# A change to a kernel

A Trainium2 kernel in raw Bass. Each change is traced through the code before it is run; then its result is given, and at the end why.

## The inputs

The reference program's inputs, by name, type and shape:

~~~text
x: float32 [16, 256, 512]
ctx_1024: float32 [16, 256, 512]
g_xattn: float32 [1]
g_ffn: float32 [1]
L0_xattn_igate_w: float32 [8, 1536]
L0_xattn_igate_b: float32 [8]
L0_xattn_fgate_w: float32 [8, 1536]
L0_xattn_fgate_b: float32 [8]
L0_xattn_ln_scale: float32 [512]
L0_ffn_router_w: float32 [16, 512]
L0_ffn_expert_gate: float32 [16, 512, 256]
L0_ffn_expert_up: float32 [16, 512, 256]
L0_ffn_expert_down: float32 [16, 256, 512]
L0_ffn_shared_gate: float32 [512, 512]
L0_ffn_shared_up: float32 [512, 512]
L0_ffn_shared_down: float32 [512, 512]
~~~

## The kernel

This version passes the check below. Parts that the changes do not touch are left out, as marked.

~~~python
from contextlib import ExitStack
import concourse.bass as bass
from concourse import mybir
F32 = mybir.dt.float32
F32R = mybir.dt.float32r
BF16 = mybir.dt.bfloat16
I32 = mybir.dt.int32
U32 = mybir.dt.uint32
ALU = mybir.AluOpType
ACT = mybir.ActivationFunctionType
AX_X = mybir.AxisListType.X
P = 128
B, S, D = 16, 256, 512
NH, DH = 8, 64
E, I = 16, 256
IS = 512
PARTS = ((0, 0), (0, 1), (1, 0))
FG = 32
TOPK = 2
T = B * S
ST = S // P
NT = T // P
DC = D // P
# ... lines 24 to 27 left out
QK_SCALE = DH ** -0.5
# ... lines 29 to 39 left out
PIECE = 512
RAW = 3
TRI = S + P
VW = DH + 1
# ... lines 44 to 47 left out
    def __init__(self, sem, per=1, start=0):
        self.sem, self.per, self.start = sem, per, start
    def upto(self, n, k=None):
        value = n * self.per + (self.per if k is None else k)
        if isinstance(value, int) and value <= 0:
            return 0
        return value + self.start
class Item:
    def __init__(self, i, offset):
        self.i, self.offset = i, offset
        self.n = i * 2 + offset
        self.half = i + offset // 2
        self.par = offset % 2
    def __add__(self, k):
        return Item(self.i, self.offset + k)
class Tile:
    def __init__(self, i, offset):
        self.i, self.offset = i, offset
        self.n = i * 8 + offset
        self.half = i * 4 + offset // 2
        self.lap4 = i * 2 + offset // 4
        self.lap8 = i + offset // 8
        self.par, self.four, self.eight = offset % 2, offset % 4, offset % 8
    def __add__(self, k):
        return Tile(self.i, self.offset + k)
def flamingo_kernel(nc, x, ctx_in, g_xattn, g_ffn, igate_w, igate_b, fgate_w, fgate_b, ln_scale,
# ... lines 74 to 84 left out
    with ExitStack() as stack:
# ... lines 86 to 89 left out
        bank = [stack.enter_context(nc.psum_tensor(f"bank{n}", [P, 512], F32)) for n in range(8)]
        TP, SM, MB, QK, HO, FF = bank[0], bank[1], bank[2:4], bank[4:6], bank[6], bank[7]
        GU = [FF, TP, FF, FF]
        row_columns = SM[:, 0:ST * (FG + NH)].rearrange("p (j n) -> p j n", j=ST)
        ident = sb("ident", [P, P])
        identb = sb("identb", [P, P], BF16)
# ... lines 96 to 98 left out
        mask_b = sb("mask_b", [P, P], BF16)
        head_sel = sb("head_sel", [P, NH, P], BF16)
# ... lines 101 to 117 left out
        area = [sb("area0", [P, EW]), sb("area1", [P, 2 * ST * NH * VW + 4 * TRI])]
        assert 2 * DC * S + ST * D == EW
# ... lines 120 to 123 left out
        xnT = area[0][:, 0:2 * DC * S].rearrange("p (a c s) -> p a c s", a=2, c=DC)
        ctxT = sb("ctxT", [P, 2, DC, S])
# ... lines 126 to 129 left out
        gates = sb("gates", [FG + NH, S])
        f_row = sb("f_row", [FG + NH, S])
        cum_row = f_row[0:NH, :]
        key_max_rest = sb("key_max_rest", [2 * FG + NH, S])
        key_max = key_max_rest[0:FG + NH, :]
        max_rest = key_max_rest[2 * FG:2 * FG + NH, :]
        logit_row = sb("logit_row", [E, S])
        key_log = sb("key_log", [P, 2, ST, NH])
        max_row = sb("max_row", [NH, S])
        max_mid = sb("max_mid", [2 * FG + NH, S], BF16)[2 * FG:2 * FG + NH, :]
        max_parts = sb("max_parts", [P, 2, S], BF16)
# ... lines 141 to 148 left out
        heads = area[0][:, 2 * DC * S:EW].rearrange("p (j d) -> p j d", j=ST)
# ... lines 150 to 158 left out
        rows = x2n[0:E].rearrange("p a j d -> p (a j) d")
        gate_rows, router_rows = rows[:, 0:3, :].rearrange("p a d -> p (a d)"), rows[:, 3, :]
        x2nT = sb("x2nT", [P, 2, DC, S], F32R)
# ... lines 162 to 177 left out
        silu_t = sb("silu_t", [P, S])
        sh_act = sb("sh_act", [P, 2, S])
        sh_actT = sb("sh_actT", [P, 2, SC, S], F32R)
# ... lines 181 to 203 left out
        act_t, act_g, act_a = (ctxT[:, :, k, :] for k in range(3))
# ... lines 205 to 222 left out
        h_rstd_made = event("h_rstd_made")
# ... lines 224 to 239 left out
        qk_made = event("qk_made", NH)
        max_spread = event("max_spread", NH)
        decay_made = event("decay_made", NH)
        c_made = event("c_made", NH)
        pv_made = event("pv_made", NH)
        norm_step = event("norm_step", 4 * NH // 2)
        heads_made = event("heads_made", NH // 2)
        post_step = event("post_step", 5 * ST)
        x2_made = event("x2_made", ST)
# ... lines 249 to 317 left out
        def _(sp):
# ... lines 319 to 324 left out
            def load_piece(e, k):
                to = raw[:, k % RAW, :]
                if k < DC:
                    for at, of in ((0, expert_gate), (I, expert_up)):
                        src = of[bass.ds(e, 1), k * P:(k + 1) * P, :].rearrange("a p i -> (a p) i")
                        sp.dma_start(to[:, at:at + I], src).then_inc(raw_in[k % RAW].sem, 16)
                else:
                    src = expert_down[bass.ds(e, 1), (k - DC) * P:(k - DC + 1) * P, :].rearrange("a p i -> (a p) i")
                    for at in (0, I):
                        sp.dma_start(to[:, at:at + I], src[:, at:at + I]).then_inc(raw_in[k % RAW].sem, 16)
# ... lines 335 to 346 left out
            def store_normed(b):
                sp.wait_ge(x2n_made.sem, x2n_made.upto(b.n))
                apart(sp)
                sp.wait_ge(normed_out[b.par].sem, normed_out[b.par].upto(b.half - 1))
# ... lines 351 to 353 left out
            def store_base(b):
                sp.wait_ge(base_made.sem, base_made.upto(b.n))
                apart(sp)
                sp.wait_ge(base_stored[b.par].sem, base_stored[b.par].upto(b.half - 1))
# ... lines 358 to 360 left out
            def step(t, more=True, x_more=True, pieces=True, first=False, last=False, route=True, rest=True):
                C, G, H = t + 3, t + -1, t + -2
                e = None if last else t.n + 1
                e_next = None if last else (0 if first == "end" else t.n + 2)
                if pieces:
                    for k in range(3):
                        next_piece(t, k, e, 0 if last else e_next)
# ... lines 368 to 373 left out
                if x_more:
                    sp.wait_ge(x_in[C.par].sem, x_in[C.par].upto(C.half - 1))
                    apart(sp)
                    if not isinstance(C.n, int) or C.n >= BASE:
                        sp.wait_ge(base_stored[C.par].sem, base_stored[C.par].upto(C.half - BASE // 2))
# ... lines 379 to 409 left out
            step(Item(0, B - 1), more=False, x_more=False, last=True)
# ... lines 411 to 454 left out
        def _(pool):
# ... lines 456 to 473 left out
            def other_constants():
                const(g.memset(identb[:], 0.0))
# ... lines 476 to 478 left out
                const(g.memset(mask_b[:], 0.0))
                const(g.memset(head_sel[:], 0.0))
                const(g.memset(v_aug[:], 1.0))
                const(g.memset(taken[:], 0.0))
                const(g.memset(max_parts[:], 0.0))
# ... lines 484 to 488 left out
                select(identb[:], 1.0, ALU.not_equal, 0, 1, [[-1, P]])
                select(before_b[:], 0.0, ALU.is_gt, 0, -1, [[1, P]])
                select(mask_b[:], MASK, ALU.is_ge, 0, -1, [[1, P]])
                for part in range(3):
                    select(head_sel[:], 1.0, ALU.not_equal, -32 * part, 1, [[-1, NH], [0, P]])
# ... lines 494 to 501 left out
            def values(b):
                pool.wait_ge(c_in[b.par].sem, c_in[b.par].upto(b.half))
                pool.wait_ge(pv_made.sem, pv_made.upto(b.n - 2))
                apart(pool)
                g.tensor_copy(v_aug[:, b.par, :, :, 0:DH],
# ... lines 507 to 527 left out
            def x2_stats(b):
                rstd(b, x2_var_made, x2_var, x2_rstd, x2_rstd_made)
# ... lines 530 to 534 left out
            def split_shared():
                for k in range(3):
# ... lines 537 to 540 left out
                    whole = slice(k * DC * D, (k + 1) * DC * D)
# ... lines 542 to 550 left out
            def piece(t, k):
                pool.wait_ge(piece_hi.sem, piece_hi.upto(t.n, k + 1))
                apart(pool)
                at = slice(k * PIECE, (k + 1) * PIECE)
                g.tensor_tensor(split[:, 1, at], raw[:, k % RAW, :], split[:, 0, at], ALU.subtract
                                ).then_inc(piece_lo.sem, 1)
# ... lines 557 to 561 left out
            def step(t, ahead=True, front=True, attend=True, route=True, rest=True):
                N, F, A, G, H = t + 2, t + 1, t, t + -1, t + -2
                if rest:
                    keep(H, 1)
                if attend:
                    piece(A, 0)
                if route:
                    h_stats(G)
                if attend:
                    piece(A, 1)
# ... lines 572 to 577 left out
                if attend:
                    piece(A, 2)
                if route:
                    x2_stats(G)
                if front:
                    values(F)
                if attend:
                    piece(A, 3)
                if rest and route:
                    scatter(H)
                if attend:
                    piece(A, 4)
                if route:
                    keep(G, 0)
                if attend:
                    piece(A, 5)
            def drain(G, H):
                keep(H, 1)
                h_stats(G)
                x2_stats(G)
# ... lines 598 to 614 left out
            step(Item(0, B - 1), ahead=False, front=False)
            drain(Item(0, B - 1), Item(0, B - 2))
            pad_rows()
            step(Item(0, B + 1), ahead=False, front=False, attend=False, route=False)
# ... lines 619 to 658 left out
        def _(act):
# ... lines 660 to 679 left out
            def turn_ctx(b, j):
                act.wait_ge(ctx_turned.sem, ctx_turned.upto(b.n, j + 1))
                act.wait_ge(qk_made.sem, qk_made.upto(b.n - 2))
                turn_out(j, ctxT[:, b.par]).then_inc(ctxT_made.sem, 1)
            def turn_x(b, j):
                act.wait_ge(xn_turned.sem, xn_turned.upto(b.n, j + 1))
                turn_out(j, xnT[:, b.par]).then_inc(xnT_made.sem, 1)
            def turn(b, j):
                act.wait_ge(x2_turned.sem, x2_turned.upto(b.n, j + 1))
                act.wait_ge(sh_made.sem, sh_made.upto(b.n - 1))
                turn_out(j, x2nT[:, 0]).then_inc(x2nT_made.sem, 1)
            def log_gates(b):
                act.wait_ge(f_abs_made.sem, f_abs_made.upto(b.n))
                s.activation(f_row[FG:, :], f_row[FG:, :], ACT.Exp, scale=-1.0).then_inc(f_exp_made.sem, 1)
                act.wait_ge(f_exp_made.sem, f_exp_made.upto(b.n))
                s.activation(f_row[FG:, :], f_row[FG:, :], ACT.Ln, bias=1.0).then_inc(f_ln_made.sem, 1)
# ... lines 696 to 699 left out
                             ).then_inc(floor_made.sem, 1)
            def head(b, h):
                act.wait_ge(key_made.sem, key_made.upto(b.n))
                act.wait_ge(max_spread.sem, max_spread.upto(b.n, h + 1))
                act.wait_ge(c_made.sem, c_made.upto(b.n, h - 1))
                k = h % 2
                s.activation(decay[:, k, 0:S], MB[k][:, 0:S], ACT.Exp,
                             bias=key_log[:, b.par, 0, h:h + 1], scale=-1.0)
                s.activation(decay[:, k, S:TRI], MB[k][:, S:TRI], ACT.Exp,
                             bias=key_log[:, b.par, 1, h:h + 1], scale=-1.0).then_inc(decay_made.sem, 1)
            def top(b):
                act.wait_ge(gap_made.sem, gap_made.upto(b.n))
                s.activation(gap_exp[:, :], gap[:, :], ACT.Exp).then_inc(gap_exp_made.sem, 1)
            def shared(b, m):
                act.wait_ge(sh_made.sem, sh_made.upto(b.n, m + 1))
                act.wait_ge(sh_silu_made.sem, sh_silu_made.upto(b.n, m))
                s.activation(silu_t[:, :], GU[m][:, 0:S], ACT.Tanh, scale=0.5).then_inc(sh_tanh_made.sem, 1)
            def keep(b, m):
                act.wait_ge(sh_act_made.sem, sh_act_made.upto(b.n, m + 1))
                act.wait_ge(sh_down_made.sem, sh_down_made.upto(b.n - 1))
                s.copy(sh_actT[:, 0, m, :], sh_act[:, m % 2, :]).then_inc(sh_hi_made.sem, 1)
            def piece(t, k):
                act.wait_ge(raw_in[k % RAW].sem, raw_in[k % RAW].upto(t.n * 2 + k // RAW))
                apart(act)
                if isinstance(t.n, int) and t.n == 0:
                    act.wait_ge(shared_in.sem, shared_in.upto(2))
                else:
                    act.wait_ge(piece_out[k].sem, piece_out[k].upto(t.n - 1))
                    apart(act)
                s.copy(split[:, 0, k * PIECE:(k + 1) * PIECE], raw[:, k % RAW, :]).then_inc(piece_hi.sem, 1)
            def pad_rows():
                act.wait_ge(pads_made.sem, pads_made.upto(0))
                for e in range(E // 2, 3 * E // 4):
                    row = act.value_load(pad_tab[0:1, e:e + 1], min_val=0, max_val=DUMP - P)
                    act.dma_start(routed[bass.ds(row, P), :], pad_meta[:, :]).then_inc(padded.sem, 16)
            def step(t, front=True, attend=True, route=True, rest=True):
# ... lines 736 to 785 stand in the diff
                    shared(G, 1)
                if front:
                    columns(F)
            def drain(G, H):
                keep(H, 1)
                shared(H, 2)
                keep(H, 2)
                top(H)
                shared(H, 3)
                keep(H, 3)
                turn(G, 0)
                turn(G, 1)
                top(G)
                shared(G, 0)
                keep(G, 0)
                shared(G, 1)
            step(Item(0, -1), attend=False, route=False, rest=False)
            step(Item(0, 0), route=False, rest=False)
            step(Item(0, 1), rest=False)
            step(Item(0, 2))
            with act.Fori(0, (B - 6) // 2) as i:
                step(Item(i, 3))
                step(Item(i, 4))
            step(Item(0, B - 3))
            step(Item(0, B - 2))
            step(Item(0, B - 1), front=False)
            drain(Item(0, B - 1), Item(0, B - 2))
            pad_rows()
            step(Item(0, B + 1), front=False, attend=False, route=False)
            def copy_x(t):
                act.wait_ge(xt_turned.sem, xt_turned.upto(t.n))
                s.copy(xtT[:, 0, t.par, :], bank[t.par][:, :]).then_inc(xtT_made.sem, 1)
            def tanh_gate(t):
                act.wait_ge(gu_made.sem, gu_made.upto(t.n))
                s.activation(act_t[:, t.par, :], bank[2 + t.par][:, 0:I], ACT.Tanh, scale=0.5
# ... lines 821 to 853 left out
        def _(pe):
            mm, tr = nc.tensor.matmul, nc.tensor.transpose
# ... lines 856 to 859 left out
            for c in range(DC):
                last = tr(SM[:, (3 * DC + c) * 16:(3 * DC + c + 1) * 16],
                          router_rows[:, c * P:(c + 1) * P], ident[0:E, 0:E])
            last.then_inc(wT_made.sem, 1)
            pe.wait_ge(wT_copied.sem, 7)
            def turn_tile(src):
                for c in range(DC):
                    last = tr(TP[:, c * P:(c + 1) * P], src[:, c * P:(c + 1) * P], ident[:, :])
                return last
            def turn(b, j, front):
                pe.wait_ge(x2n_made.sem, x2n_made.upto(b.n, j + 1))
                pe.wait_ge(x2lo_made.sem, x2lo_made.upto(b.n, j))
                if front:
                    pe.wait_ge(xnT_made.sem, xnT_made.upto(b.n + 2))
                else:
                    pe.wait_ge(xnT_made.sem, xnT_made.upto(B - 1))
                turn_tile(x2n[:, b.par, j, :]).then_inc(x2_turned.sem, 1)
            def turn_ctx(b, j):
                pe.wait_ge(c_in[b.par].sem, c_in[b.par].upto(b.half))
                pe.wait_ge(ctxT_made.sem, ctxT_made.upto(b.n, j))
                pe.wait_ge(xnT_made.sem, xnT_made.upto(b.n - 1))
                pe.wait_ge(x2lo_made.sem, x2lo_made.upto(b.n - 3))
                pe.wait_ge(sh_act_made.sem, sh_act_made.upto(b.n - 3, 2))
                turn_tile(cs_in[:, b.par, j, :]).then_inc(ctx_turned.sem, 1)
            def turn_x(b, j):
                pe.wait_ge(xn_made.sem, xn_made.upto(b.n, j + 1))
                pe.wait_ge(ctxT_made.sem, ctxT_made.upto(b.n))
                pe.wait_ge(xnT_made.sem, xnT_made.upto(b.n, j))
                turn_tile(xn[:, :]).then_inc(xn_turned.sem, 1)
            def gates_pe(b):
                pe.wait_ge(xnT_made.sem, xnT_made.upto(b.n))
                pe.wait_ge(ctxT_made.sem, ctxT_made.upto(b.n))
                pe.wait_ge(key_made.sem, key_made.upto(b.n - 1))
                for c in range(2 * DC):
                    src = (xnT if c < DC else ctxT)[:, b.par, c % DC, :]
                    last = mm(SM[0:FG + NH, 0:S], gate_wT[:, c, :], src, start=(c == 0), stop=(c == 2 * DC - 1))
                last.then_inc(gates_made.sem, 1)
            def columns(b, route):
                pe.wait_ge(pool_const.sem, POOL_CONSTS)
                pe.wait_ge(row_step.sem, row_step.upto(b.n, 5))
                if route:
                    pe.wait_ge(logits_made.sem, logits_made.upto(b.n - 2))
                else:
                    pe.wait_ge(gates_read.sem, gates_read.upto(b.n))
                apart(pe)
# ... lines 905 to 928 stand in the diff
                pe.wait_ge(v_made.sem, v_made.upto(b.n))
                if h % 2 == 0:
                    pe.wait_ge(heads_made.sem, heads_made.upto(b.n, h // 2))
                r = 2 * k * VW
                mm(HO[:, r:r + VW], cmat[:, k, 0:P], v_aug[:, b.par, 0, h, :], start=True, stop=True)
                mm(HO[:, r + VW:r + 2 * VW], cmat[:, k, P:S], v_aug[:, b.par, 0, h, :],
                   start=True, stop=False)
                mm(HO[:, r + VW:r + 2 * VW], cmat[:, k, S:TRI], v_aug[:, b.par, 1, h, :],
                   start=False, stop=True).then_inc(pv_made.sem, 1)
            def rank(b, front, attend):
                pe.wait_ge(chosen_made.sem, chosen_made.upto(b.n, 2))
                if front:
                    pe.wait_ge(gates_read.sem, gates_read.upto(b.n + 3))
                elif attend:
                    pe.wait_ge(key_made.sem, key_made.upto(b.n + 2))
                mm(SM[:, 0:E], before_b[:, :], chosen[:, 0, :], start=True, stop=False)
                mm(SM[:, 0:E], ones_b[:, :], taken[:, b.par, :], start=False, stop=True)
                mm(SM[:, E:2 * E], before_b[:, :], chosen[:, 1, :], start=True, stop=False)
                mm(SM[:, E:2 * E], ones_b[:, :], taken_mid[:, :], start=False, stop=True
                   ).then_inc(ranks_made.sem, 1)
            def router(b, front):
                pe.wait_ge(x2lo_made.sem, x2lo_made.upto(b.n))
                pe.wait_ge(place_step.sem, place_step.upto(b.n - 1, 1))
                if front:
                    pe.wait_ge(gates_read.sem, gates_read.upto(b.n + 2))
                for c in range(DC):
                    for p, (w_part, x_part) in enumerate(PARTS):
                        last = mm(SM[:, 0:S], router_wT[:, w_part, c, :], x2nT[:, x_part, c, :],
                                  start=(c + p == 0), stop=(c == DC - 1 and p == 2))
                last.then_inc(router_made.sem, 1)
            def logits_pe(b):
                pe.wait_ge(logit_row_made.sem, logit_row_made.upto(b.n))
                apart(pe)
                for j in range(ST):
                    last = tr(SM[:, j * E:(j + 1) * E], logit_row[:, j * P:(j + 1) * P], ident[0:E, 0:E])
                last.then_inc(logits_turned.sem, 1)
            def shared(b, m):
                pe.wait_ge(shared_in.sem, shared_in.upto(0))
                pe.wait_ge(x2lo_made.sem, x2lo_made.upto(b.n))
                if m == 0:
                    pe.wait_ge(base_made.sem, base_made.upto(b.n - 1))
                elif m > 1:
                    pe.wait_ge(sh_act_made.sem, sh_act_made.upto(b.n, 1 if m == 2 else 3))
                for at, w in ((0, sh_gate), (S, sh_up)):
                    for c in range(DC):
                        for p, (w_part, x_part) in enumerate(PARTS):
                            last = mm(GU[m][:, at:at + S], w[:, w_part, c, m * P:(m + 1) * P], x2nT[:, x_part, c, :],
                                      start=(c + p == 0), stop=(c == DC - 1 and p == 2))
                last.then_inc(sh_made.sem, 1)
            def shared_down(b, j):
                pe.wait_ge(sh_act_made.sem, sh_act_made.upto(b.n))
                if j:
                    pe.wait_ge(base_made.sem, base_made.upto(b.n, j))
                for m in range(SC):
                    pe.wait_ge(sh_lo_made.sem, sh_lo_made.upto(b.n, m + 1))
                    for p, (w_part, x_part) in enumerate(PARTS):
                        last = mm(FF[:, :], sh_actT[:, x_part, m, j * P:(j + 1) * P], sh_down[:, w_part, m, :],
                                  start=(m + p == 0), stop=(m == SC - 1 and p == 2))
                last.then_inc(sh_down_made.sem, 1)
            def count_rows(b):
                pe.wait_ge(chosen_made.sem, chosen_made.upto(B - 1))
                pe.wait_ge(place_step.sem, place_step.upto(B - 1, 1))
                mm(SM[:, 0:E], ones_b[:, :], taken[:, B % 2, :], start=True, stop=True).then_inc(counts_made.sem, 1)
# ... lines 992 to 1055 stand in the diff
                turn(G, 0, False)
                shared_down(H, 0)
                turn(G, 1, False)
                rank(H, False, False)
                router(G, False)
                shared_down(H, 1)
                logits_pe(G)
                rank(G, False, False)
                count_rows(G)
                shared(G, 0)
                shared(G, 1)
            step(Item(0, -1), attend=False, route=False, rest=False)
            step(Item(0, 0), route=False, rest=False)
            step(Item(0, 1), rest=False)
            step(Item(0, 2))
            with pe.Fori(0, (B - 6) // 2) as i:
                step(Item(i, 3))
                step(Item(i, 4))
            step(Item(0, B - 3))
            step(Item(0, B - 2))
            step(Item(0, B - 1), front=False)
            drain(Item(0, B - 1), Item(0, B - 2))
            pe.wait_ge(table_step.sem, TABLE_STEPS)
            tr(SM[0:1, 0:P], tile_info[:, 2:3], ident[:, :])
            tr(SM[0:1, P:2 * P], tile_info[:, 3:4], ident[:, :]).then_inc(tables_turned.sem, 1)
            step(Item(0, B + 1), front=False, attend=False, route=False)
            def turn_rows(n, t, k):
                pe.wait_ge(xt_in[k].sem, n)
                pe.wait_ge(xt_lo_made.sem, xt_lo_made.upto(t.n - 2))
                for c in range(DC):
                    last = tr(bank[t.par][:, c * P:(c + 1) * P], xt[:, k, c * P:(c + 1) * P], ident[:, :])
                last.then_inc(xt_turned.sem, 1)
            def expert_of(t):
                return pe.value_load(expert_tab[0:1, bass.ds(t.n, 1)], min_val=0, max_val=E - 1)
            def gate_up(t, e, slot):
                pe.wait_ge(expert_in.sem, e + 1)
                pe.wait_ge(xt_lo_made.sem, xt_lo_made.upto(t.n))
                pe.wait_ge(act_made.sem, act_made.upto(t.n - 2))
                for c in range(DC):
                    for p, (w_part, x_part) in enumerate(PARTS):
                        last = mm(bank[2 + t.par][:, :], xtT[:, x_part, t.par, c * P:(c + 1) * P],
                                  w_gu[:, bass.ds(slot, 1), w_part, c, :].rearrange("p a i -> p (a i)"),
                                  start=(c + p == 0), stop=(c == DC - 1 and p == 2))
                last.then_inc(gu_made.sem, 1)
            def turn_act(t):
                pe.wait_ge(act_made.sem, act_made.upto(t.n))
                pe.wait_ge(actT_made.sem, actT_made.upto(t.n - 1))
                for c in range(IC):
                    last = tr(bank[4][:, c * P:(c + 1) * P], act_a[:, t.par, c * P:(c + 1) * P], ident[:, :])
                last.then_inc(act_turned.sem, 1)
            def down(t):
# ... lines 1107 to 1109 left out
                for c in range(IC):
                    for p, (w_part, x_part) in enumerate(PARTS):
                        last = mm(bank[5 + t.par][:, :], act_aT[:, x_part, t.par, c * P:(c + 1) * P],
                                  w_dn[:, bass.ds(slot, 1), w_part, c, :].rearrange("p a i -> p (a i)"),
                                  start=(c + p == 0), stop=(c == IC - 1 and p == 2))
                last.then_inc(y_made.sem, 1)
# ... lines 1116 to 1139 left out
        def _(dve):
# ... lines 1141 to 1163 left out
            def stats(b):
                dve.wait_ge(x_in[b.par].sem, x_in[b.par].upto(b.half))
# ... lines 1166 to 1180 left out
            def read_gates(b):
                dve.wait_ge(gates_made.sem, gates_made.upto(b.n))
                for k in range(2):
                    rows = slice(k * FG, k * FG + NH)
                    v.tensor_scalar(gates[rows, :], SM[rows, 0:S], gate_bias[rows, :], None, ALU.add
                                    ).then_inc(gates_read.sem, 1)
                dve.wait_ge(gates_read.sem, gates_read.upto(b.n))
                v.scalar_tensor_tensor(f_row[FG:, :], gates[FG:, :], -1.0, gates[FG:, :], ALU.mult, ALU.max
                                       ).then_inc(f_abs_made.sem, 1)
            def rows(b):
# ... lines 1191 to 1195 left out
                v.tensor_tensor_scan(cum_row[:, :], one[FG:FG + NH, :].to_broadcast([NH, S]), f_row[FG:, :],
# ... lines 1197 to 1206 left out
                dve.wait_ge(max_spread.sem, max_spread.upto(b.n - 2))
                v.tensor_copy(max_parts[0:NH, b.par, :], max_row[:, :]).then_inc(row_step.sem, 1)
                dve.wait_ge(row_step.sem, row_step.upto(b.n, 6))
                v.tensor_tensor(max_rest[:, :], max_row[:, :], max_parts[0:NH, b.par, :], ALU.subtract
# ... lines 1211 to 1214 left out
                v.tensor_copy(max_parts[32:32 + NH, b.par, :], max_mid[:, :]).then_inc(row_step.sem, 1)
                v.tensor_tensor(max_parts[64:64 + NH, b.par, :], max_rest[:, :], max_mid[:, :],
                                ALU.subtract).then_inc(row_step.sem, 1)
            def columns(b):
                dve.wait_ge(columns_turned.sem, columns_turned.upto(b.n))
                dve.wait_ge(decay_made.sem, decay_made.upto(b.n - 2))
                v.tensor_copy(key_log[:, b.par], row_columns[:, :, 0:NH]).then_inc(key_made.sem, 1)
                v.tensor_copy(max_log[:, :, :], row_columns[:, :, FG:]).then_inc(key_made.sem, 1)
            def head(b, h):
                k = h % 2
                dve.wait_ge(qk_made.sem, qk_made.upto(b.n, h + 1))
                dve.wait_ge(decay_made.sem, decay_made.upto(b.n, h + 1))
                dve.wait_ge(pv_made.sem, pv_made.upto(b.n, h - 1))
                v.scalar_tensor_tensor(cmat[:, k, :], QK[k][:, 0:TRI], QK_SCALE, decay[:, k, :],
                                       ALU.mult, ALU.mult).then_inc(c_made.sem, 1)
            def out_pair(b, q):
                dve.wait_ge(pv_made.sem, pv_made.upto(b.n, 2 * q + 2))
                dve.wait_ge(floor_made.sem, floor_made.upto(b.n))
                pair = HO[:, 0:2 * ST * VW].rearrange("p (h j w) -> p h j w", h=2, w=VW)
                v.scalar_tensor_tensor(norm[:, :, :], pair[:, :, :, DH], -1.0,
                                       norm_floor[:, b.par, :, 2 * q:2 * q + 2].rearrange("p j h -> p h j"),
                                       ALU.mult, ALU.max).then_inc(norm_step.sem, 1)
                dve.wait_ge(norm_step.sem, norm_step.upto(b.n, 4 * q + 1))
                v.tensor_tensor(norm_abs[:, :, :], pair[:, :, :, DH], norm[:, :, :], ALU.max
                                ).then_inc(norm_step.sem, 1)
                dve.wait_ge(norm_step.sem, norm_step.upto(b.n, 4 * q + 2))
                v.tensor_scalar(norm_e[:, :, :], norm_abs[:, :, :], NORM_EPS, None, ALU.add
                                ).then_inc(norm_step.sem, 1)
                dve.wait_ge(norm_step.sem, norm_step.upto(b.n, 4 * q + 3))
                v.reciprocal(norm_inv[:, :, :], norm_e[:, :, :]).then_inc(norm_step.sem, 1)
                dve.wait_ge(norm_step.sem, norm_step.upto(b.n, 4 * q + 4))
                v.tensor_tensor(
                    heads[:, :, 2 * q * DH:(2 * q + 2) * DH].rearrange("p j (h d) -> p h j d", h=2),
                    pair[:, :, :, 0:DH], norm_inv[:, :, :].unsqueeze(3).to_broadcast([P, 2, ST, DH]),
                    ALU.mult).then_inc(heads_made.sem, 1)
# ... lines 1250 to 1264 left out
            def x2_add(b):
                dve.wait_ge(post_step.sem, post_step.upto(b.n, 3 * ST))
                dve.wait_ge(h_rstd_made.sem, h_rstd_made.upto(b.n))
                for j in range(ST):
                    v.scalar_tensor_tensor(base_tile(b, j), heads[:, j, :], h_rstd[:, j:j + 1],
                                           base_tile(b, j), ALU.mult, ALU.add
                                           ).then_inc(x2_made.sem, 1)
            def x2_stats(b):
                for j in range(ST):
                    dve.wait_ge(x2_made.sem, x2_made.upto(b.n, j + 1))
                    apart(dve)
                    v.bn_stats(x2_stat[:, j, :], base_tile(b, j)).then_inc(post_step.sem, 1)
                for j in range(ST):
                    dve.wait_ge(post_step.sem, post_step.upto(b.n, 3 * ST + j + 1))
                    apart(dve)
                    v.bn_aggr(x2_mv[:, j, :], x2_stat[:, j, :]).then_inc(post_step.sem, 1)
                dve.wait_ge(post_step.sem, post_step.upto(b.n))
                v.tensor_scalar(x2_var[:, :], x2_mv[:, :, 1], LN_EPS, None, ALU.add
                                ).then_inc(x2_var_made.sem, 1)
            def post_norm(b):
                dve.wait_ge(x2_rstd_made.sem, x2_rstd_made.upto(b.n))
                dve.wait_ge(normed_out[b.par].sem, normed_out[b.par].upto(b.half - 1))
                apart(dve)
                dve.wait_ge(x2_turned.sem, x2_turned.upto(b.n - 2))
                for j in range(ST):
                    v.tensor_scalar(x2n[:, b.par, j, :], base_tile(b, j), x2_mv[:, j, 0:1],
                                    x2_rstd[:, j:j + 1], ALU.subtract, ALU.mult).then_inc(x2n_made.sem, 1)
            def router(b):
                dve.wait_ge(router_made.sem, router_made.upto(b.n))
                v.tensor_copy(logit_row[:, :], SM[0:E, 0:S]).then_inc(logit_row_made.sem, 1)
# ... lines 1295 to 1298 left out
            def top(b):
# ... lines 1300 to 1333 left out
                dve.wait_ge(scattered[b.par].sem, scattered[b.par].upto(b.half - 1))
# ... lines 1335 to 1338 left out
                v.tensor_scalar(token[:, :], token[:, :], float(S), None, ALU.add).then_inc(token_made.sem, 1)
            def rank(b):
# ... lines 1341 to 1348 left out
                dve.wait_ge(place_step.sem, place_step.upto(b.n, 2))
                v.tensor_reduce(slot_f[:, :], place_pick[:, :, :], AX_X, ALU.add).then_inc(place_step.sem, 1)
                dve.wait_ge(place_step.sem, place_step.upto(b.n, 3))
                dve.wait_ge(scattered[b.par].sem, scattered[b.par].upto(b.half - 1))
                v.tensor_copy(slot_u[:, b.par, :], slot_f[:, :]).then_inc(slots_made.sem, 1)
            def shared(b, m):
                dve.wait_ge(sh_tanh_made.sem, sh_tanh_made.upto(b.n, m + 1))
                dve.wait_ge(sh_lo_made.sem, sh_lo_made.upto(b.n, m - 1))
                v.scalar_tensor_tensor(sh_act[:, m % 2, :], silu_t[:, :], 1.0, GU[m][:, 0:S], ALU.add, ALU.mult
                                       ).then_inc(sh_silu_made.sem, 1)
                dve.wait_ge(sh_silu_made.sem, sh_silu_made.upto(b.n, m + 1))
                v.scalar_tensor_tensor(sh_act[:, m % 2, :], sh_act[:, m % 2, :], 0.5, GU[m][:, S:2 * S],
                                       ALU.mult, ALU.mult).then_inc(sh_act_made.sem, 1)
            def turn(b, j):
                dve.wait_ge(x2nT_made.sem, x2nT_made.upto(b.n, j + 1))
                own = x2nT[:, :, :, j * P:(j + 1) * P]
                v.tensor_tensor(own[:, 1], TP[:, :].rearrange("p (c t) -> p c t", c=DC), own[:, 0], ALU.subtract
                                ).then_inc(x2lo_made.sem, 1)
            def shared_down(b, j):
                dve.wait_ge(sh_down_made.sem, sh_down_made.upto(b.n, j + 1))
                v.scalar_tensor_tensor(base_tile(b, j), FF[:, :], tanh_g[:, 1:2], base_tile(b, j),
                                       ALU.mult, ALU.add
                                       ).then_inc(base_made.sem, 1)
            steps = [0]
            def then(ins):
                steps[0] += 1
                ins.then_inc(table_step.sem, 1)
                dve.wait_ge(table_step.sem, steps[0])
            def count_rows(b):
                then(v.memset(zeros, 0.0))
                dve.wait_ge(counts_made.sem, counts_made.upto(0))
                then(v.tensor_copy(count[:, :], SM[:, 0:E]))
                then(v.tensor_tensor(pad_f[:, :], count[:, :], expert_row[:, :], ALU.add))
                v.tensor_copy(pad_tab[:, :], pad_f[0:1, :]).then_inc(pads_made.sem, 1)
            def step(t, ahead=True, front=True, attend=True, route=True, rest=True):
# ... lines 1384 to 1442 stand in the diff
                if route:
                    shared(G, 0)
                    keep_logits(G)
# ... lines 1446 to 1453 stand in the diff
                center(G)
                x2_add(G)
                x2_stats(G)
                top(H)
                shared(H, 3)
                post_norm(G)
                turn(G, 0)
                shared_down(H, 0)
                turn(G, 1)
                rank(H)
                router(G)
                shared_down(H, 1)
                keep_logits(G)
                top(G)
                rank(G)
                count_rows(G)
                shared(G, 0)
                shared(G, 1)
            stats(Item(0, 0))
            step(Item(0, -1), attend=False, route=False, rest=False)
            step(Item(0, 0), route=False, rest=False)
            step(Item(0, 1), rest=False)
            step(Item(0, 2))
            with dve.Fori(0, (B - 6) // 2) as i:
                step(Item(i, 3))
                step(Item(i, 4))
            step(Item(0, B - 3))
            step(Item(0, B - 2), ahead=False)
            step(Item(0, B - 1), ahead=False, front=False)
            drain(Item(0, B - 1), Item(0, B - 2))
            then(v.tensor_scalar(count_i[:, :], count[:, :], float(P - 1), None, ALU.add))
            then(v.tensor_scalar(tiles_i[:, :], count_i[:, :], P.bit_length() - 1, None,
                                 ALU.arith_shift_right))
            then(v.tensor_copy(tiles_f[:, :], tiles_i[:, :]))
            then(v.tensor_tensor_scan(tile_end[:, :], tiles_f[:, :], zeros[:, 0:E], 0.0, ALU.add, ALU.add))
# ... lines 1489 to 1504 left out
            step(Item(0, B + 1), ahead=False, front=False, attend=False, route=False)
# ... lines 1506 to 1547 left out
_OUTS = [((B, S, D), 'float32')]
# ... lines 1549 to 1566 left out
~~~

## The check

Each version is built for the chip and then run in the instruction-level simulator with its race detector on. The run must end, and the outputs must be finite and agree with the reference within bounds. A version can fail by a data race, a semaphore race, a deadlock, NaN or inf, wrong values, a read of memory that it has not written, or a refusal by the build. The simulator fills memory that was never written with NaN and refuses most reads of bytes that still belong to an earlier tile.

## Change 1, to the kernel above

~~~diff
--- before.py
+++ after.py
@@ -736,50 +736,46 @@
                 F, A, G, H = t + 1, t, t + -1, t + -2
                 if attend:
                     head(A, 0)
+                    head(A, 1)
                     piece(A, 0)
                 if rest:
                     keep(H, 1)
                     shared(H, 2)
-                if attend:
-                    head(A, 1)
+                if front:
+                    turn_ctx(F, 0)
+                if attend:
+                    head(A, 2)
+                    head(A, 3)
                     piece(A, 1)
-                if front:
-                    turn_ctx(F, 0)
                 if rest:
                     keep(H, 2)
                     shared(H, 3)
-                if attend:
-                    head(A, 2)
                 if front:
                     turn_ctx(F, 1)
                 if rest:
                     keep(H, 3)
                 if attend:
+                    head(A, 4)
+                    head(A, 5)
                     piece(A, 2)
-                    head(A, 3)
                 if front:
                     turn_x(F, 0)
-                if attend:
-                    head(A, 4)
-                    piece(A, 3)
-                if front:
                     turn_x(F, 1)
                 if rest and route:
                     top(H)
                 if attend:
-                    head(A, 5)
+                    head(A, 6)
+                    head(A, 7)
+                    piece(A, 3)
                     piece(A, 4)
                 if route:
                     turn(G, 0)
-                if attend:
-                    head(A, 6)
+                if front:
+                    log_gates(F)
+                if route:
+                    turn(G, 1)
+                if attend:
                     piece(A, 5)
-                if route:
-                    turn(G, 1)
-                if attend:
-                    head(A, 7)
-                if front:
-                    log_gates(F)
                 if route:
                     shared(G, 0)
                     keep(G, 0)
@@ -905,24 +901,25 @@
                 for j in range(ST):
                     last = tr(row_columns[:, j, :], key_max[:, j * P:(j + 1) * P], ident[0:FG + NH, 0:FG + NH])
                 last.then_inc(columns_turned.sem, 1)
-            def head(b, h):
-                k = h % 2
-                rows = slice(DH * (h % 2), DH * (h % 2) + DH)
-                c = h // 2
+            def pair(b, q):
                 pe.wait_ge(xnT_made.sem, xnT_made.upto(b.n))
                 pe.wait_ge(ctxT_made.sem, ctxT_made.upto(b.n))
                 pe.wait_ge(row_step.sem, row_step.upto(b.n))
-                pe.wait_ge(c_made.sem, c_made.upto(b.n, h - 1))
-                pe.wait_ge(decay_made.sem, decay_made.upto(b.n, h - 1))
-                mm(QK[k][:, 0:S], ctxT[rows, b.par, c, 0:P], xnT[rows, b.par, c, 0:S],
-                   start=True, stop=True)
-                mm(QK[k][:, S:TRI], ctxT[rows, b.par, c, P:S], xnT[rows, b.par, c, P:S],
-                   start=True, stop=True).then_inc(qk_made.sem, 1)
-                for at, n in ((0, S), (S, P)):
-                    mm(MB[k][:, at:at + n], head_sel[0:96, h, :], max_parts[0:96, b.par, S - n:S],
-                       start=True, stop=False)
-                    last = mm(MB[k][:, at:at + P], identb[:, :], mask_b[:, :], start=False, stop=True)
-                last.then_inc(max_spread.sem, 1)
+                pe.wait_ge(c_made.sem, c_made.upto(b.n, 2 * q))
+                pe.wait_ge(decay_made.sem, decay_made.upto(b.n, 2 * q))
+                for at, frm, n in ((0, 0, S), (S, P, P)):
+                    for k in range(2):
+                        half = slice(DH * k, DH * (k + 1))
+                        last = mm(QK[k][:, at:at + n], ctxT[half, b.par, q, frm:frm + P], xnT[half, b.par, q, S - n:S],
+                                  start=True, stop=True)
+                        if at:
+                            last.then_inc(qk_made.sem, 1)
+                for k in range(2):
+                    for at, n in ((0, S), (S, P)):
+                        mm(MB[k][:, at:at + n], head_sel[0:96, 2 * q + k, :], max_parts[0:96, b.par, S - n:S],
+                           start=True, stop=False)
+                        last = mm(MB[k][:, at:at + P], identb[:, :], mask_b[:, :], start=False, stop=True)
+                    last.then_inc(max_spread.sem, 1)
             def pv(b, h):
                 k = h % 2
                 pe.wait_ge(c_made.sem, c_made.upto(b.n, h + 1))
@@ -992,64 +989,55 @@
             def step(t, front=True, attend=True, route=True, rest=True):
                 F, A, G, H = t + 1, t, t + -1, t + -2
                 if attend:
-                    head(A, 0)
+                    pair(A, 0)
                 if rest:
                     shared(H, 2)
                 if attend:
-                    head(A, 1)
                     pv(A, 0)
+                    pv(A, 1)
                 if front:
                     turn_ctx(F, 0)
+                if attend:
+                    pair(A, 1)
                 if rest:
                     shared(H, 3)
                 if attend:
-                    head(A, 2)
-                    pv(A, 1)
+                    pv(A, 2)
+                    pv(A, 3)
                 if front:
                     turn_ctx(F, 1)
+                if attend:
+                    pair(A, 2)
                 if rest:
                     shared_down(H, 0)
-                if attend:
-                    head(A, 3)
                 if front:
                     turn_x(F, 0)
                 if attend:
-                    pv(A, 2)
-                    head(A, 4)
+                    pv(A, 4)
+                    pv(A, 5)
                 if front:
                     turn_x(F, 1)
                 if attend:
-                    pv(A, 3)
+                    pair(A, 3)
                 if rest:
                     shared_down(H, 1)
                 if front:
                     gates_pe(F)
                 if attend:
-                    head(A, 5)
+                    pv(A, 6)
+                    pv(A, 7)
                 if route:
                     turn(G, 0, front)
-                if attend:
-                    pv(A, 4)
-                    head(A, 6)
-                if route:
-                    turn(G, 1, front)
                 if rest and route:
                     rank(H, front, attend)
-                if attend:
-                    pv(A, 5)
-                    head(A, 7)
-                if route:
+                if route:
+                    turn(G, 1, front)
                     router(G, front)
                     shared(G, 0)
                     logits_pe(G)
-                if attend:
-                    pv(A, 6)
-                if route:
                     shared(G, 1)
                 if front:
                     columns(F, route)
-                if attend:
-                    pv(A, 7)
             def drain(G, H):
                 shared(H, 2)
                 shared(H, 3)
@@ -1384,59 +1372,58 @@
                 N, F, A, G, H = t + 2, t + 1, t, t + -1, t + -2
                 if attend:
                     head(A, 0)
+                    head(A, 1)
                 if route:
                     h_stats(G)
                 if rest:
                     shared(H, 2)
-                if attend:
-                    head(A, 1)
                 if route:
                     center(G)
+                if attend:
+                    out_pair(A, 0)
+                if route:
+                    x2_add(G)
+                if attend:
+                    head(A, 2)
+                    head(A, 3)
                 if ahead:
                     stats(N)
                 if rest:
                     shared(H, 3)
-                if attend:
-                    head(A, 2)
+                if route:
+                    x2_stats(G)
+                if attend:
+                    out_pair(A, 1)
                 if front:
                     norm_front(F, 0)
-                if route:
-                    x2_add(G)
-                if attend:
-                    out_pair(A, 0)
+                if attend:
+                    head(A, 4)
+                    head(A, 5)
+                if route:
+                    post_norm(G)
                 if rest:
                     shared_down(H, 0)
-                if attend:
-                    head(A, 3)
                 if front:
                     norm_front(F, 1)
-                if route:
-                    x2_stats(G)
-                if attend:
-                    head(A, 4)
-                    out_pair(A, 1)
-                if route:
-                    post_norm(G)
+                if attend:
+                    out_pair(A, 2)
                 if rest and route:
                     top(H)
+                if attend:
+                    head(A, 6)
+                    head(A, 7)
                 if rest:
                     shared_down(H, 1)
-                if attend:
-                    head(A, 5)
+                if front:
+                    read_gates(F)
                 if route:
                     turn(G, 0)
-                if front:
-                    read_gates(F)
-                if attend:
-                    head(A, 6)
-                if route:
-                    turn(G, 1)
                 if rest and route:
                     rank(H)
                 if attend:
-                    head(A, 7)
-                    out_pair(A, 2)
-                if route:
+                    out_pair(A, 3)
+                if route:
+                    turn(G, 1)
                     router(G)
                 if front:
                     rows(F)
@@ -1446,8 +1433,6 @@
                     shared(G, 1)
                 if front:
                     columns(F)
-                if attend:
-                    out_pair(A, 3)
             def drain(G, H):
                 h_stats(G)
                 shared(H, 2)
~~~

### Trace

1. Hunks in order.
 - ACT `step`: heads run in pairs (0,1), (2,3), (4,5), (6,7). Pieces, `turn_ctx`, `turn_x` and `turn` move around them, and `log_gates(F)` now sits between `turn(G, 0)` and `turn(G, 1)`. Touched: `decay`, MB (banks 2, 3), TP (bank 0), `f_row`, `split`.
 - PE `head(b, h)` becomes `pair(b, q)`: QK (banks 4, 5), MB, `qk_made`, `max_spread`, waits on `c_made` and `decay_made` at 2q.
 - PE `step`: `pair`/`pv` pairs, `rank(H)` between the two turns, `pv(A, 6)` and `pv(A, 7)` moved before `turn(G, 0)`. Touched: HO (bank 6), SM (bank 1), TP, FF (bank 7).
 - DVE `step`: heads in pairs, `out_pair(A, q)` earlier; `out_pair(A, 0)` now stands between `center(G)` and `x2_add(G)`; `rank(H)` before `turn(G, 1)`. Touched: `heads`, `cmat`, `norm*`, base tiles.
 - DVE `step` end: the late `out_pair(A, 3)` is removed.

2. Shapes in `pair`. With `((0, 0, S), (S, P, P))`, the first trip multiplies `ctxT[half, .., 0:128]` by `xnT[half, .., 0:256]` into columns 0:256. The second uses `ctxT[.., 128:256]` and `xnT[.., 128:256]` into columns 256:384. These are the old operands. k=0 uses partitions 0:64 and k=1 uses 64:128, matching the old `DH * (h % 2)`, and c = h // 2 = q.

3. Could the alternating row tiles collide in PSUM? k=0 writes bank 4 and k=1 writes bank 5, so the two row tiles never share a bank. Every QK write is a complete group with `start=True, stop=True`, so clearing bits loses no sum. In MB each start matmul is followed at once by its mask accumulation, before the next start in that bank. No fault there.

4. Counts. `if at: last.then_inc(qk_made.sem, 1)` fires for k=0 and then k=1, giving two per pair and eight per item, which is `NH`. The trailing `last.then_inc(max_spread.sem, 1)` also fires twice. DVE head 2q reads bank 4, and PE's k=1 QK matmuls write bank 5, which is a different bank. ACT head 2q on MB[0] beside PE on MB[1] is likewise apart.

5. Bank reuse. Pair 1 waits `c_made.upto(b.n, 2)` and `decay_made.upto(b.n, 2)`: DVE has finished both QK banks and ACT both MB banks. Pair 0 waits for k=0, meaning n*8, all of the previous item. Pair 3 waits for 6. `decay[:, k]` is guarded by ACT's `c_made.upto(b.n, h - 1)`, and `cmat[:, k]` by DVE's `pv_made.upto(b.n, h - 1)`. All close.

6. HO. `pv(A, 2)` waits `heads_made.upto(b.n, 1)`, which `out_pair(A, 0)` raises on its last HO read. On DVE `out_pair(A, 0)` needs `pv_made` 2 and now precedes `head(A, 2)`. PE issues `pv(A, 0)`, `pv(A, 1)` before `pair(A, 1)`, so there is no cycle. The same holds at q=1, 2 and 3.

7. Is there a cycle elsewhere? In the early part PE runs pair 0, `shared(H, 2)`, pv 0 and 1, `turn_ctx(F, 0)`. ACT supplies head 0, head 1, `keep(H, 1)`, `shared(H, 2)`, `turn_ctx`. DVE supplies head 0, head 1, `h_stats`, `shared(H, 2)`. `x2_add(G)` needs Pool's `h_stats(G)`, which follows Pool `piece(A, 0)`, fed by ACT after head 1. `post_norm(G)` needs Pool `x2_stats(G)` after `piece(A, 2)`, which ACT reaches after head 5, and DVE has issued head 5 by then. Pool's `scatter(H)` waits on DVE `rank(H)`, and PE `rank(H)` comes after `turn(G, 0)`; ACT `turn(G, 0)` comes after pieces 3 and 4, whose raw slots 0 and 1 are released by Pool pieces 0 and 1. No cycle shows in the printed lines; the SP order and Pool lines 572 to 577 are left out.

8. SM order on PE: `gates_pe(F)`, `rank(H)`, `router(G)`, `logits_pe(G)`, `columns(F)`. `rank` waits `gates_read.upto(b.n + 3)` and `router` waits `place_step.upto(b.n - 1, 1)`. DVE runs `read_gates`, `rank`, `router` in the same order. ACT `log_gates(F)` waits `f_abs_made`, raised by `read_gates(F)`, which DVE now runs before `turn(G, 0)`. This closes too.

9. The moved `out_pair(A, 0)`: whose `heads` does it overwrite? The declaration is `heads = area[0][:, 2 * DC * S:EW].rearrange("p (j d) -> p j d", j=ST)`, one [128, 2, 512] buffer with no parity index. `out_pair(A, 0)` writes `heads[:, :, 2 * q * DH:(2 * q + 2) * DH]`, which for q=0 is columns 0:128 of both j. `x2_add(G)` reads `heads[:, j, :]`, columns 0:512, as the attention output of G = A − 1. The ranges overlap in columns 0:128.

10. First trips. `Item(0, -1)` has no attend, and `Item(0, 0)` has `route=False`, so only `out_pair(0, q)` fills `heads`. At `Item(0, 1)`, A=1 and G=0: DVE issues head 0, head 1, `h_stats(0)`, `center(0)`, then `out_pair(1, 0)`, then `x2_add(0)`. The old order had `x2_add(G)` before `out_pair(A, 0)`. Now item 0's columns 0:128 are replaced by item 1's before the residual addition. Loop trips (A=3, 4, ...) repeat this; at `Item(0, B - 1)` A=15 overwrites G=14. Only the drain's `x2_add(15)` has no intruder.

11. Does anything order that read after that write? `x2_add` waits `post_step.upto(b.n, 3 * ST)` and `h_rstd_made.upto(b.n)` for item G. The first carries a G count for work ahead of the base addition; `x2_stats` supplies the steps past it, from `3 * ST + j + 1`. The second comes from Pool's `h_stats(G)`, fed by G's statistics. Neither counts `out_pair(A, 0)`, whose last instruction raises only `heads_made`, and `x2_add` has no `heads_made` wait. Its internal `norm_step` waits precede that last write.

12. Is DVE program order enough for a race detector? The Trainium skill's VectorE page says the drain does not make a same-engine read-after-write safe, and that a tail of the previous output can be read stale. The kernel itself waits on its own engine between dependent steps, as in `dve.wait_ge(norm_step.sem, norm_step.upto(b.n, 4 * q + 4))`. The new pair is exactly such a dependency: `out_pair`'s final `tensor_tensor` writes `heads`, and the next DVE instruction reads it with no covering wait.

13. Remaining places. `x2_stats` after `shared(H, 3)` waits `x2_made`. `out_pair(A, 1)` and later come after `x2_add(G)` on the same queue, as in the old order. `norm_floor[:, b.par]` for F has the other parity. `columns(F)` writes `max_parts` and `key_log` nowhere against A. Nothing further.

14. Weighing. `out_pair(A, 0)` before `x2_add(G)` is wrong on every schedule. It is met first at `Item(0, 1)` as an unordered same-engine write and read of `heads`, so the forecast is a data race. Were same-queue order accepted, the output would instead be finite and wrong in 15 of 16 items, so wrong values is the second possibility. No deadlock is expected.

Verdict before the run: it fails with a data race (chance of passing: 3 in 100).

### Result

The version failed with a data race.

~~~text
RaceCondition: Single-core race (core 0)
READ(area0) without proper synchronization with prior op WRITE(area0) which is DVE instruction #99, but this READ is only synchronized with DVE instructions through #98.
Prior Instruction I-8178 : DVE TensorTensor wait:S[norm_step]>=20 out=[dt.float32@area0_set+2048:[[3072, 128], [64, 2], [512, 2], [1, 64]]] in=[dt.float32@bank6_set:[[512, 128], [65, 4], [1, 64]], dt.float32@norm_inv_set:[[4, 128], [1, 4], [0, 64]]] op=AluOpType.mult  update:S[heads_made]++1
Current Instruction I-8181 : DVE TensorScalarPtr wait:S[h_rstd_made]>=1 out=[dt.float32@base_out_set:[[8192, 128], [1, 512]]] in=[dt.float32@area0_set+2048:[[3072, 128], [1, 512]], dt.float32@h_rstd_set:[[2, 128], [1, 1]], dt.float32@base_out_set:[[8192, 128], [1, 512]]] op0=AluOpType.mult reverse0=False op1=AluOpType.add reverse1=False apply_transpose=False is_tensor_scalar_addr=False is_scalar_tensor_tensor=True is_tensor_tensor_scan=False negate_second_output=False  update:S[x2_made]++1
~~~

## Trying a fix

Steps 9 to 12 found this. The WRITE, I-8178, is the last `tensor_tensor` of `out_pair(A, 0)` for item 1: `norm_step` 20 is 16 + 4. The READ of `area0`, I-8181, is `x2_add(G)` for item 0. The repair must read `heads` before the next item writes it; a wait would only make the wrong values ordered.

~~~diff
--- before.py
+++ after.py
@@ -1380,9 +1380,7 @@
                 if route:
                     center(G)
+                    x2_add(G)
                 if attend:
                     out_pair(A, 0)
-                if route:
-                    x2_add(G)
-                if attend:
                     head(A, 2)
                     head(A, 3)
~~~

`x2_add(G)` again consumes all 512 columns before `out_pair(A, 0)` writes 128 of them, as in the passing kernel, and no count changes. The new risk is a cycle: `out_pair(A, 0)` now stands behind `h_rstd_made`. Pool raises that after `piece(A, 0)` and `keep(H, 1)`, which ACT feeds after heads 0 and 1 alone, so none shows. A second fault in left-out lines that the first one hid remains possible. Chance of passing: 87 in 100.

The patched version passed the check.

The run confirms that with `x2_add(G)` ahead of `out_pair(A, 0)` the check passes; the patched version was not run on a chip. The patch cures the fault and adds no wait. It gives up only the place of `out_pair(A, 0)` before `x2_add(G)`; the rest of the change stays. The forecast's "Pool raises that after `piece(A, 0)`" rests on left-out lines: the body of Pool's `h_stats` is not printed. The other moves were not tested one by one.

## Why change 1 failed

The deciding rule is the checker's, given by the message: DVE order alone does not order this read after that write. Before the change, `x2_add(G)` read the older item from the one buffer `heads` before `out_pair(A, 0)` wrote the newer one, and that write stood behind `out_pair`'s own `norm_step` waits.

The result on a chip would be wrong too. By the code's own order the first 128 columns receive the newer item's output, so finite wrong data follows wherever the write has landed.

The trace in hindsight. Steps 9 to 12 decided it.

Step 13 is false in "`columns(F)` writes `max_parts` and `key_log`": DVE's `columns` writes `key_log` and `max_log`; `max_parts` is written in `rows`.

In step 7, what `h_stats(G)` supplies, the release of the raw slots and what `scatter(H)` waits for rest on left-out lines. So does what step 11 says of the sources of the counts on `post_step` up to `3 * ST` and on `h_rstd_made`, and so does step 13's "`norm_floor[:, b.par]` for F", whose writer is not printed.

The patched version settles the doubts of steps 3 to 8 about pairs, banks and cycles for this check. The wrong values named in step 14 come from the same reordering, and the patched version does not have them.

To carry over. When a software-pipelined step is reordered, check for each buffer that the last reader of the older item still precedes the first writer of the newer item in the same copy. A buffer with no index that changes with the item, such as `heads`, has only one copy, so the very next item writes it. Then check which wait covers any read that now follows a write.
